# A change to a kernel

A Trainium2 kernel in raw Bass. Each change is traced through the code before it is run; then its result is given, and at the end why.

## The kernel

This version passes the check below. Parts that the changes do not touch are left out, as marked.

~~~python
from contextlib import ExitStack
import concourse.bass as bass
from concourse import mybir
N, D, E, R, B = 3125, 64, 103125, 32, 30
LO, HI = 125, 25
P = 128
J = 4
GE = J * P
NG = -(-E // GE)
C = -(-NG // P)
GP = C * P
NPAIR = NG // 2
NQUAD = NG // 4
ONE = LO
W = 18
KW = W * HI
ND = N + 19
Q2 = 2
KW2 = Q2 * LO
ROUND = 12582912.0
FAR = -1048576.0
EPS = 1e-5
TOPVAL = 1024.0
TINY = 1e-30
RW = (R + 1) * D
KEYS, LOS, KEY2, ROWS = range(4)
def build(nc, x, src, dst, typ, w, b, basis, coeff, selfw, bias, out):
    fp32, i32 = mybir.dt.float32, mybir.dt.int32
    fp16 = mybir.dt.float16
    ALU, ACT, AX = mybir.AluOpType, mybir.ActivationFunctionType, mybir.AxisListType
    ctx = ExitStack()
    with ctx:
        def sb(name, shape, dt):
            return ctx.enter_context(nc.sbuf_tensor(name, shape, dt))
        def sem(name):
            return ctx.enter_context(nc.semaphore(name))
        rel_dram = nc.dram_tensor("rel_dram", (R, D, D), fp32, kind="Internal").ap()
        count_dram = nc.dram_tensor("count_dram", (HI, N), fp16, kind="Internal").ap()
        deg_dram = nc.dram_tensor("deg_dram", (N,), fp32, kind="Internal").ap()
        table = nc.dram_tensor("table", (N * R, D), fp32, kind="Internal").ap()
        adj = sb("adj", [P, HI, ND], fp16)
        adj_flat = adj[:, :, :].rearrange("p h n -> p (h n)")
        def inside(first_hi, words, dt=fp32):
            start = first_hi * ND
            return adj_flat[:, start:start + 2 * words].bitcast(dt)
        TM = C * GE
        TAIL = 12
        def tm(n, dt=fp32):
            start = 18 * ND + n * 2 * TM
            return adj_flat[:, start:start + 2 * TM].bitcast(dt)
        raw = [tm(n, i32) for n in range(3)]
        srcF, dstF, typF, hiF, keyF, key2F = (tm(n) for n in range(3, 9))
        eid = adj_flat[:, 18 * ND + 9 * 2 * TM:18 * ND + 9 * 2 * TM + 2 * GE].bitcast(fp32)
        basis_sb = inside(12, D * D)
        rel_sb = inside(15, D * D)
        oh2 = inside(0, 2 * J * KW2).rearrange("p (s j k) -> p s j k", s=2, j=J)
        got = inside(13, 4 * J * D).rearrange("p (s j d) -> p s j d", s=4, j=J)
        acc = inside(4, (HI + Q2) * D)
        y = inside(7, HI * D).rearrange("p (h d) -> p h d", h=HI)
        iota_2 = inside(9, KW2)
        y2 = inside(10, HI * D).rearrange("p (h d) -> p h d", h=HI)
        u0 = sb("u0", [P, 2 * RW], fp16)
        split1 = u0[:, 0:HI * 2 * D].rearrange("p (h d) -> p h d", h=HI)
        xT = u0[0:D, 0:2 * J * P * 2].bitcast(fp32).rearrange("p (s n) -> p s n", s=2)
        rel16 = u0[:, :].rearrange("p (k n) -> p k n", k=2)
        u1 = sb("u1", [P, 4 * J * GP], fp16)
        split2 = u1[:, 0:HI * 2 * D].rearrange("p (h d) -> p h d", h=HI)
        keys = u1[:, 0:2 * J * GP].bitcast(fp32).rearrange("p (j g) -> p j g", j=J)
        los = u1[:, 2 * J * GP:4 * J * GP].bitcast(fp32).rearrange("p (j g) -> p j g", j=J)
        head = u1[:, 0:2 * (2 * D + B + R)].bitcast(fp32)
        wt, wsb = head[0:D, 0:D], head[0:D, D:2 * D]
        cfsb, cft = head[0:R, 2 * D:2 * D + B], head[0:B, 2 * D + B:]
        key2 = sb("key2", [P, J, GP], fp32)
        rows = sb("rows", [P, J, GP], fp32)
        prop = sb("prop", [P, HI, D], fp32)
        xs = sb("xs", [P, HI, D], fp32)
        u2 = sb("u2", [P, 2 * J * (KW + P)], fp16)
        relF = u2[:, 0:2 * RW].bitcast(fp32)
        ohk = u2[:, 0:2 * J * KW].rearrange("p (s j k) -> p s j k", s=2, j=J)
        ohl = u2[:, 2 * J * KW:].rearrange("p (s j k) -> p s j k", s=2, j=J)
        stage = u2[:, 0:4 * 2 * 512].bitcast(fp32).rearrange("p (s n) -> p s n", s=4)
        iota_k = sb("iota_k", [P, KW], fp16)
        ident = sb("ident", [P, P], fp32)
        bvec = sb("bvec", [P, D], fp32)
        biasvec = sb("biasvec", [P, D], fp32)
        sm = sb("sm", [P, 6], fp32)
        sm2 = sb("sm2", [P, 6], fp32)
        tabl = sb("tabl", [D, GP], i32)
# ... lines 89 to 91 left out
        dinv = sb("dinv", [P, HI], fp32)
        dinv2 = sb("dinv2", [P, HI], fp32)
        rind = sb("rind", [P, HI], fp32)
        deg = sb("deg", [P, HI], fp32)
        u3 = sb("u3", [P, 7 * D], fp32)
        tmp = u3[:, 0:3 * D].rearrange("p (n d) -> p n d", n=3)
        x1 = u3[:, 3 * D:5 * D].rearrange("p (s d) -> p s d", s=2)
        x16 = u3[:, 5 * D:7 * D].bitcast(fp16).rearrange("p (s k d) -> p s k d", s=2, k=2)
        away4 = u0[:, 0:4 * J * LO].rearrange("p (s j k) -> p s j k", s=4, j=J)
        x1T = u2[:, 4 * 2 * 512:4 * 2 * 512 + 2 * P].rearrange("p (s n) -> p s n", s=2)
        ident16 = sb("ident16", [P, P], fp16)
        onesrow = sb("onesrow", [1, P], fp32)
        top = sb("top", [P, 2], fp32)
        one_top = sb("one_top", [1, 4], fp32)
        scales = sb("scales", [P, 4], fp32)
        dinv_s = sb("dinv_s", [P, HI], fp32)
        stats = sb("stats", [P, 6], fp32)
        mv = sb("mv", [P, 2], fp32)
        rstd = sb("rstd", [P, 2], fp32)
        idx = sb("idx", [P, 4, J], i32)
        count_part = split1[:, :, 0:HI]
        degp = u2[:, 0:2 * HI].bitcast(fp32)
        degh = u2[0:HI, 2 * HI:2 * HI + 2 * LO].bitcast(fp32)
        mean = inside(6, 2 * HI)[:, 0:HI]
        var = inside(6, 2 * HI)[:, HI:]
        epsv = sb("epsv", [P, 1], fp32)
        ps = ctx.enter_context(nc.psum_tensor("ps", [P, 8, 512], fp32))
# ... lines 119 to 121 left out
        s_x, s_small, s_basis, s_self, s_rel, s_relw, s_bias = (sem(n) for n in ("s_x", "s_small", "s_basis", "s_self", "s_rel", "s_relw", "s_bias"))
        s_c0, s_ident, s_const, s_eid = (sem(n) for n in ("s_c0", "s_ident", "s_const", "s_eid"))
        s_head, s_wt, s_relps, s_relsb, s_xT, s_xTs, s_xw, s_xws = (sem(n) for n in ("s_head", "s_wt", "s_relps", "s_relsb", "s_xT", "s_xTs", "s_xw", "s_xws"))
        d_step = sem("d_step")
        s_keysF, s_keyT, s_keysb, s_rowT, s_rows, s_zero = (sem(n) for n in ("s_keysF", "s_keyT", "s_keysb", "s_rowT", "s_rows", "s_zero"))
        key_ready, win_done, win_free = (sem(n) for n in ("key_ready", "win_done", "win_free"))
        s_deg, s_prop, s_hop, s_hopfree, s_split2, s_var, s_std = (sem(n) for n in ("s_deg", "s_prop", "s_hop", "s_hopfree", "s_split2", "s_var", "s_std"))
        s_x1, s_x1ps, s_x1T, s_y, s_ysb, s_selfps, s_selfsb = (sem(n) for n in ("s_x1", "s_x1ps", "s_x1T", "s_y", "s_ysb", "s_selfps", "s_selfsb"))
        s_yout = [sem(f"s_yout{i}") for i in range(4)]
        s_adjfree, s_accz, slot_taken = sem("s_adjfree"), sem("s_accz"), sem("slot_taken")
        oh2_ready, msg_done, msg_free, idx_ready = (sem(n) for n in ("oh2_ready", "msg_done", "msg_free", "idx_ready"))
        s_got = [sem(f"s_got{i}") for i in range(4)]
        s_cnt, s_degp, lo_ready, s_away, s_lo1 = (sem(n) for n in ("s_cnt", "s_degp", "lo_ready", "s_away", "s_lo1"))
        s_id16, s_rel16, s_top, s_topT, s_onetop, s_scale = (sem(n) for n in ("s_id16", "s_rel16", "s_top", "s_topT", "s_onetop", "s_scale"))
        s_fv, s_fs, s_fin, s_out = sem("s_fv"), sem("s_fs"), sem("s_fin"), sem("s_out")
        block = ctx.enter_context(nc.Block())
        FULL = E // GE
        TOP = FULL - P
        LAST = E - FULL * GE
        @block.sync
        def _(sp):
            sp.wait_ge(s_pad, 3)
            for a, r, s in ((dst, raw[1], s_dst), (src, raw[0], s_src), (typ, raw[2], s_typ)):
                v = r.rearrange("p (c e) -> p c e", c=C)
                sp.dma_start(v[:, 0, :], a[0:P * GE].rearrange("(p e) -> p e", p=P)).then_inc(s, 16)
                sp.dma_start(v[0:TOP, 1, :], a[P * GE:FULL * GE].rearrange("(p e) -> p e", e=GE)).then_inc(s, 16)
                sp.dma_start(v[TOP:TOP + 1, 1, 0:LAST], a[FULL * GE:E].rearrange("(p e) -> p e", p=1)).then_inc(s, 16)
            sp.wait_ge(s_relsb, 8)
            sp.dma_start(rel_dram.rearrange("r i o -> r (i o)"), rel_sb[0:R, :]).then_inc(s_relw, 16)
            sp.wait_ge(s_relw, 16)
            sp.wait_ge(s_prop, 1)
            sp.dma_start(count_dram[None, :, :], adj[ONE:ONE + 1, :, 0:N]).then_inc(s_cnt, 16)
            sp.wait_ge(s_cnt, 16)
            sp.dma_start(count_part[0:LO], count_dram.rearrange("h (p m) -> p h m", p=LO)).then_inc(s_cnt, 16)
            sp.wait_ge(s_degp, 1)
            sp.dma_start(deg_dram.rearrange("(p m) -> p m", p=LO), degp[0:LO, :]).then_inc(s_cnt, 16)
            sp.wait_ge(s_cnt, 48)
            sp.dma_start(degh, deg_dram.rearrange("(h l) -> h l", l=LO)).then_inc(s_cnt, 16)
            sp.wait_ge(s_deg, 1)
            for half in (relF[0:D], relF[D:2 * D]):
                sp.dma_start(half[:, 0:R * D].rearrange("i (r o) -> i r o", r=R), rel_dram.rearrange("r i o -> i r o")).then_inc(s_rel, 16)
                sp.dma_start(half[:, R * D:(R + 1) * D], selfw).then_inc(s_rel, 16)
            tv = table.rearrange("(n r) d -> n (r d)", r=R)
            for q in range(HI):
                for c in range(4):
                    sp.wait_ge(s_ysb, 4 * q + c + 1)
                    sp.dma_start(tv[q * LO:(q + 1) * LO, c * 512:(c + 1) * 512], stage[0:LO, c, :]).then_inc(s_yout[c], 16)
            sp.wait_ge(s_fin, 1)
            sp.dma_start(out.rearrange("(h l) d -> l h d", l=LO), y[0:LO, :, :]).then_inc(s_out, 16)
            sp.wait_ge(s_out, 16)
        @block.gpsimd
        def _(pool):
            pool.memset(raw[0], 0).then_inc(s_pad, 1)
            pool.memset(raw[1], N - 1).then_inc(s_pad, 1)
            pool.memset(raw[2], 0).then_inc(s_pad, 1)
            pool.memset(ident[:], 0.0).then_inc(s_c0, 1)
            pool.wait_ge(s_c0, 1)
            pool.affine_select(out=ident[:], in_=ident[:], compare_op=ALU.not_equal, fill=1.0, base=0,
                               pattern=[[-1, P]], channel_multiplier=1).then_inc(s_ident, 1)
            pool.iota(eid, [[1, GE]], base=P * GE - E, channel_multiplier=GE,
                      allow_small_or_imprecise_dtypes=True).then_inc(s_eid, 1)
            pool.iota(iota_k[:], [[1, KW]], base=0, channel_multiplier=0, allow_small_or_imprecise_dtypes=True).then_inc(s_const, 1)
            pool.memset(onesrow[:], 1.0).then_inc(s_c0, 1)
            pool.memset(ohl, 0.0).then_inc(s_c0, 1)
            pool.wait_ge(s_c0, 3)
            pool.memset(ohl[:, :, :, ONE:ONE + 1], 1.0).then_inc(s_lo1, 1)
            pool.nop().then_inc(s_const, 1)
            pool.memset(epsv[:], EPS).then_inc(s_const, 1)
            pool.memset(inside(0, TAIL * ND // 2), 0.0).then_inc(s_zero, 1)
            pool.wait_ge(s_keyT, 8)
            pool.wait_ge(s_relw, 16)
            pool.memset(inside(TAIL, 5 * ND // 2), 0.0).then_inc(s_zero, 1)
            pool.wait_ge(s_rows, 1)
            m2 = pool.value_load(passes[0:1, 1:2], min_val=1, max_val=N)
            for c in range(4):
                pool.wait_ge(s_yout[c], 16 * HI)
            pool.iota(iota_2, [[1, KW2]], base=0, channel_multiplier=0, allow_small_or_imprecise_dtypes=True).then_inc(s_const, 1)
            with pool.Fori(0, m2) as v:
                def gather(g, s):
                    pool.wait_ge(idx_ready, v * NG + g + 1)
                    pool.sem_inc(slot_taken, 1)
                    for j in range(J):
                        pool.indirect_dma_start(got[:, s, j, :], None, table,
                                                bass.IndirectOffsetOnAxis(ap=idx[:, s, j:j + 1], axis=0)).then_inc(s_got[s], 16)
                with pool.Fori(0, NQUAD) as i:
                    for s in range(4):
                        gather(i * 4 + s, s)
                for s in range(2):
                    gather(NQUAD * 4 + s, s)
        @block.scalar
        def _(act):
            act.dma_start(wsb, w).then_inc(s_small, 16)
            act.dma_start(cfsb, coeff).then_inc(s_small, 16)
            act.dma_start(xs[0:LO, :, :], x.rearrange("(h l) d -> l h d", l=LO)).then_inc(s_x, 16)
            act.dma_start(basis_sb[0:B, :], basis.rearrange("b i o -> b (i o)")).then_inc(s_basis, 16)
            act.dma_start(bvec[:], b[None, :].to_broadcast([P, D])).then_inc(s_bias, 16)
            act.dma_start(biasvec[:], bias[None, :].to_broadcast([P, D])).then_inc(s_bias, 16)
            act.wait_ge(s_head, 2)
            act.copy(wt, ps[0:D, 0, 0:D]).then_inc(s_wt, 1)
            act.copy(cft, ps[0:B, 1, 0:R]).then_inc(s_wt, 1)
            for k in range(8):
                act.wait_ge(s_relps, k + 1)
                act.copy(rel_sb[0:R, k * 512:(k + 1) * 512], ps[0:R, 2 + k % 2, :]).then_inc(s_relsb, 1)
            for k in range(7):
                n = min(4, HI - 4 * k)
                act.wait_ge(s_xT, k + 1)
                if k >= 2:
                    act.wait_ge(s_xw, k - 1)
                act.copy(xT[:, k % 2, 0:n * LO], ps[0:D, 4 + k % 2, 0:n * LO]).then_inc(s_xTs, 1)
                act.wait_ge(s_xw, k + 1)
                act.copy(prop[0:LO, 4 * k:4 * k + n, :], ps[0:LO, 6 + k % 2, 0:n * D].rearrange("p (n d) -> p n d", n=n)).then_inc(s_xws, 1)
            act.wait_ge(s_rows, 1)
# ... lines 234 to 238 left out
            with act.Fori(0, m1) as v:
                def distance(g, s):
                    act.wait_ge(lo_ready, v * NG + g + 1)
                    for j in range(J):
                        last = act.activation(away4[:, s, j, :], iota_k[:, 0:LO], ACT.Abs, bias=los[:, j, bass.ds(g, 1)])
                    last.then_inc(s_away, 1)
                def one_hot(g, s):
                    act.wait_ge(s_away, v * NG + g + 1)
                    act.wait_ge(win_done, v * NG + g + 1)
                    act.activation(ohl[:, s % 2, :, 0:LO], away4[:, s, :, :], ACT.Relu, scale=-1.0, bias=1.0).then_inc(lo_ready, 1)
                distance(0, 0)
                with act.Fori(0, NQUAD) as i:
                    for s in range(4):
# ... lines 252 to 256 left out
            act.wait_ge(s_var, 1)
            act.wait_ge(s_const, 3)
            act.activation(dinv[:], deg[:], ACT.Sqrt).then_inc(s_std, 1)
            for q in range(HI):
                act.wait_ge(s_var, q + 2)
                act.activation(rstd[0:LO, q % 2:q % 2 + 1], mv[0:LO, 1:2], ACT.Sqrt, bias=epsv[0:LO, :]).then_inc(s_std, 1)
                act.wait_ge(s_x1ps, q + 1)
                act.copy(x1T[:, q % 2, 0:LO], ps16[:, 0:LO]).then_inc(s_x1T, 1)
                for c in range(4):
                    act.wait_ge(s_y, 4 * q + c + 1)
                    if q >= 1:
                        act.wait_ge(s_yout[c], 16 * q)
# ... lines 269 to 272 left out
                def number(g, s):
                    act.wait_ge(msg_done, v * NG + g + 1)
                    act.copy(idx[:, s, :], rows[:, :, bass.ds(g, 1)].rearrange("p j o -> p (j o)")).then_inc(idx_ready, 1)
                with act.Fori(0, NQUAD) as i:
                    for s in range(4):
                        number(i * 4 + s, s)
                for s in range(2):
                    number(NQUAD * 4 + s, s)
            act.wait_ge(s_fv, 1)
            act.activation(var[0:LO, :], var[0:LO, :], ACT.Sqrt, bias=epsv[0:LO, :], scale=1.0 / D).then_inc(s_fs, 1)
        @block.tensor
        def _(pe):
            pe.wait_ge(s_ident, 1)
# ... lines 286 to 291 left out
                if k >= 2:
                    pe.wait_ge(s_relsb, k - 1)
                pe.matmul(ps[0:R, 2 + k % 2, :], cft, basis_sb[0:B, k * 512:(k + 1) * 512], start=True, stop=True).then_inc(s_relps, 1)
            pe.wait_ge(s_x, 16)
            def x_transpose(k):
                n = min(4, HI - 4 * k)
                if k >= 2:
                    pe.wait_ge(s_xTs, k - 1)
                for m in range(n):
                    last = pe.transpose(ps[0:D, 4 + k % 2, m * LO:(m + 1) * LO], xs[0:LO, 4 * k + m, :], ident[0:LO, 0:LO])
                last.then_inc(s_xT, 1)
            x_transpose(0)
            for k in range(7):
                if k < 6:
                    x_transpose(k + 1)
# ... lines 307 to 310 left out
                for m in range(n):
                    last = pe.matmul(ps[0:LO, 6 + k % 2, m * D:(m + 1) * D], xT[:, k % 2, m * LO:(m + 1) * LO], wt, start=True, stop=True)
                last.then_inc(s_xw, 1)
            pe.wait_ge(s_xws, 7)
            def greatest(k):
                pe.wait_ge(s_top, k + 1)
                pe.transpose(ps[0:1, 2, 0:P], top[:, k:k + 1], ident[:]).then_inc(s_topT, 1)
                pe.wait_ge(s_onetop, k + 1)
                pe.matmul(ps[:, 2, 0:2], onesrow[:], one_top[0:1, 2 * k:2 * k + 2], start=True, stop=True).then_inc(s_topT, 1)
            pe.wait_ge(s_keysF, 1)
            for k in range(6):
                last = pe.transpose(ps[0:1, k // 4, (k % 4) * P:(k % 4 + 1) * P], sm[:, k:k + 1], ident[:])
            last.then_inc(s_rowT, 1)
            for k, (arr, need) in enumerate(((srcF, 2), (typF, 2), (keyF, 3), (key2F, 3))):
                pe.wait_ge(s_keysF, need)
                v = arr.rearrange("p (c j e) -> p c j e", c=C, j=J)
                for c in range(C):
                    t = 2 + (2 * k + c) % 6
                    if 2 * k + c >= 6:
                        pe.wait_ge(s_keysb, 1)
                    for j in range(J):
                        last = pe.transpose(ps[:, t, j * P:(j + 1) * P], v[:, c, j, :], ident[:])
                    last.then_inc(s_keyT, 1)
            pe.wait_ge(s_rows, 1)
            m1 = pe.value_load(passes[0:1, 0:1], min_val=1, max_val=N)
            pe.wait_ge(s_keysb, 4)
            pe.sem_inc(win_done, 2)
            with pe.Fori(0, m1) as v:
                with pe.Fori(0, NPAIR) as i:
                    for s in range(2):
                        pe.wait_ge(lo_ready, v * NG + i * 2 + s + 5)
                        pe.wait_ge(key_ready, v * NG + i * 2 + s + 1)
                        pe.wait_ge(win_free, v * NG + i * 2 + s + 1)
                        for j in range(J):
                            last = pe.matmul(ps[:, s, 0:KW], ohl[:, s, j, :], ohk[:, s, j, :], start=(j == 0), stop=(j == J - 1))
                        last.then_inc(win_done, 1)
            greatest(0)
            pe.wait_ge(s_scale, 1)
            pe.wait_ge(s_cnt, 64)
            pe.transpose(ps[0:LO, 2, 0:HI], degh, ident[0:HI, 0:HI]).then_inc(s_deg, 1)
            def hop(q, parts, n):
                if n >= 2:
                    pe.wait_ge(s_hopfree, n - 1)
                for h in range(HI):
                    last = pe.matmul(ps[0:LO, n % 2, 0:2 * D], adj[:, h, q * LO:(q + 1) * LO], parts[:, h, :], start=(h == 0), stop=(h == HI - 1))
                last.then_inc(s_hop, 1)
# ... lines 357 to 360 left out
                    greatest(1)
            pe.wait_ge(s_split2, HI)
            hop(0, split2, HI)
            for q in range(HI):
                if q < HI - 1:
                    hop(q + 1, split2, HI + q + 1)
                if q == 0:
                    pe.wait_ge(s_rel16, 1)
                if q == 0:
                    pe.wait_ge(s_id16, 1)
                pe.wait_ge(s_x1, q + 1)
                pe.transpose(ps16[:, 0:LO], x16[0:LO, q % 2, :, :].rearrange("p t d -> p (t d)"), ident16[0:LO, 0:LO]).then_inc(s_x1ps, 1)
                pe.wait_ge(s_x1T, q + 1)
                for c in range(4):
                    if q >= 1:
                        pe.wait_ge(s_ysb, 4 * (q - 1) + c + 1)
# ... lines 377 to 405 left out
        def _(dve):
            steps = [0]
            def step(ins):
                steps[0] += 1
                ins.then_inc(d_step, 1)
                dve.wait_ge(d_step, steps[0])
            def chunked(a, c):
                return a.rearrange("p (c e) -> p c e", c=C)[:, c, :]
# ... lines 414 to 453 left out
            for k, to in enumerate((los, rows, keys, key2)):
                for c in range(C):
                    dve.wait_ge(s_keyT, 2 * k + c + 1)
                    last = dve.tensor_copy(to[:, :, c * P:(c + 1) * P],
                                           ps[:, 2 + (2 * k + c) % 6, :].rearrange("p (j n) -> p j n", j=J))
                step(last)
                dve.nop().then_inc(s_keysb, 1)
            dve.wait_ge(s_relw, 16)
            dve.memset(inside(TAIL + 5, 4 * ND), 0.0).then_inc(s_zero, 1)
            m1 = dve.value_load(passes[0:1, 0:1], min_val=1, max_val=N)
            dve.wait_ge(s_const, 3)
            dve.wait_ge(s_zero, 3)
            dve.sem_inc(win_free, 2)
            with dve.Fori(0, m1) as v:
                def one_hots(g, s):
                    for j in range(J):
                        last = dve.tensor_scalar(ohk[:, s, j, :], iota_k[:], keys[:, j, bass.ds(g, 1)], None, ALU.is_equal)
                    last.then_inc(key_ready, 1)
                def add_window(g, s, done):
                    base = dve.value_load(bases[0:1, bass.ds(g, 1)], min_val=0, max_val=N)
                    dve.wait_ge(win_done, done + 2)
                    dve.wait_ge(win_free, done + 1)
                    a = adj[:, :, bass.ds(base, W)]
                    dve.tensor_tensor(a, a, ps[:, s, 0:KW].rearrange("p (n h) -> p h n", h=HI), ALU.add).then_inc(win_free, 1)
# ... lines 478 to 492 left out
            def magnitude(k, of, want):
                step(dve.tensor_reduce(top[:, k:k + 1] if want == P else top[0:want, k:k + 1], of, axis=AX.XY if len(of.shape) == 3 else AX.X, op=ALU.max, apply_absolute_value=True))
                dve.nop().then_inc(s_top, 1)
            def scale(k):
                dve.wait_ge(s_topT, 2 * k + 1)
                a, c = one_top[0:1, 2 * k:2 * k + 1], one_top[0:1, 2 * k + 1:2 * k + 2]
                step(dve.tensor_reduce(a, ps[0:1, 2, 0:P], axis=AX.X, op=ALU.max))
                step(dve.tensor_scalar(c, a, TINY, 1.0 / TOPVAL, ALU.max, ALU.mult))
                step(dve.reciprocal(a, c))
                dve.nop().then_inc(s_onetop, 1)
                dve.wait_ge(s_topT, 2 * k + 2)
                step(dve.tensor_copy(scales[:, 2 * k:2 * k + 2], ps[:, 2, 0:2]))
                dve.nop().then_inc(s_scale, 1)
# ... lines 506 to 513 left out
            dve.memset(split1, 0.0)
            step(dve.memset(split2, 0.0))
            dve.wait_ge(s_deg, 1)
            dve.tensor_scalar(rind[0:LO, :], ps[0:LO, 2, 0:HI], 1.0, None, ALU.max)
            step(dve.tensor_scalar(deg[0:LO, :], ps[0:LO, 2, 0:HI], 1.0, None, ALU.add))
            dve.nop().then_inc(s_var, 1)
            step(dve.reciprocal(rind[0:LO, :], rind[0:LO, :]))
            dve.wait_ge(s_std, 1)
            step(dve.reciprocal(dinv[:], dinv[:]))
            dve.tensor_tensor(dinv2[:], dinv[:], dinv[:], ALU.mult)
            dve.tensor_scalar(dinv_s[:], dinv[:], scales[:, 1:2], None, ALU.mult)
            def over_blocks(a):
                return a[0:LO, :, None].to_broadcast([LO, HI, D])
            def two_parts(to, of):
                step(dve.tensor_copy(to(0), of))
                step(dve.tensor_tensor(to(1), of, to(0), ALU.subtract))
# ... lines 530 to 533 left out
            def hop_sum(n):
                dve.wait_ge(s_hop, n + 1)
                step(dve.tensor_reduce(tmp[0:LO, 0, :], ps[0:LO, n % 2, 0:2 * D].rearrange("p (k d) -> p d k", k=2), axis=AX.X, op=ALU.add))
                dve.nop().then_inc(s_hopfree, 1)
# ... lines 538 to 553 left out
            def self_part(q):
                step(dve.tensor_tensor(xs[0:LO, q, :], x1[0:LO, q % 2, :], biasvec[0:LO, :], ALU.add))
                dve.wait_ge(s_selfps, q + 1)
                dve.scalar_tensor_tensor(xs[0:LO, q, :], ps[0:LO, 7, 0:D], scales[0:LO, 3:4], xs[0:LO, q, :], ALU.mult, ALU.add).then_inc(s_selfsb, 1)
            for q in range(HI):
                hop_sum(HI + q)
                step(dve.scalar_tensor_tensor(tmp[0:LO, 0, :], tmp[0:LO, 0, :], dinv_s[0:LO, q:q + 1], prop[0:LO, q, :], ALU.mult, ALU.add))
                step(dve.scalar_tensor_tensor(tmp[0:LO, 1, :], tmp[0:LO, 0, :], 0.0, xs[0:LO, q, :], ALU.max, ALU.add))
                step(dve.bn_stats(stats[0:LO, :], tmp[0:LO, 1, :]))
                dve.bn_aggr(mv[0:LO, :], stats[0:LO, :]).then_inc(s_var, 1)
                dve.wait_ge(s_std, q + 2)
                step(dve.reciprocal(rstd[0:LO, q % 2:q % 2 + 1], rstd[0:LO, q % 2:q % 2 + 1]))
                step(dve.tensor_scalar(x1[0:LO, q % 2, :], tmp[0:LO, 1, :], mv[0:LO, 0:1], rstd[0:LO, q % 2:q % 2 + 1], ALU.subtract, ALU.mult))
                if q >= 2:
                    dve.wait_ge(s_x1ps, q - 1)
                two_parts(lambda k: x16[0:LO, q % 2, k, :], x1[0:LO, q % 2, :])
                dve.nop().then_inc(s_x1, 1)
                if q >= 1:
                    self_part(q - 1)
            self_part(HI - 1)
            m2 = dve.value_load(passes[0:1, 1:2], min_val=1, max_val=N)
            dve.memset(acc, 0.0).then_inc(s_accz, 1)
            dve.wait_ge(s_const, 4)
            dve.wait_ge(s_accz, 1)
            dve.sem_inc(msg_free, 2)
            with dve.Fori(0, m2) as v:
                def one_hots2(g, s, n):
                    dve.wait_ge(msg_done, n + 2)
                    dve.tensor_tensor(oh2[:, s, :, :], iota_2[:, None, :].to_broadcast([P, J, KW2]),
                                      key2[:, :, bass.ds(g, 1)].to_broadcast([P, J, KW2]), ALU.is_equal).then_inc(oh2_ready, 1)
                def add_message(g, s, done):
                    col = dve.value_load(columns[0:1, bass.ds(g, 1)], min_val=0, max_val=HI * D)
                    dve.wait_ge(msg_done, done + 4)
                    dve.wait_ge(msg_free, done + 1)
                    a = acc[0:LO, bass.ds(col, Q2 * D)].rearrange("p (q d) -> p q d", q=Q2)
                    dve.tensor_tensor(a, a, ps[0:LO, 2 * s:2 * s + 2, 0:D], ALU.add).then_inc(msg_free, 1)
# ... lines 590 to 598 left out
                add_message(NG - 1, 1, v * NG + NG)
                dve.tensor_scalar(key2[:], key2[:], -float(KW2), None, ALU.add).then_inc(s_accz, 1)
                dve.tensor_scalar(columns, columns, float(Q2 * D), float(HI * D), ALU.add, ALU.min).then_inc(s_accz, 1)
                dve.wait_ge(s_accz, v * 2 + 3)
            a3 = acc[0:LO, 0:HI * D].rearrange("p (h d) -> p h d", h=HI)
            yv, y2v = y[0:LO], y2[0:LO]
            step(dve.tensor_tensor(yv, a3, rind[0:LO, :, None].to_broadcast([LO, HI, D]), ALU.mult))
            step(dve.tensor_tensor(yv, yv, xs[0:LO], ALU.add))
            step(dve.tensor_reduce(mean[0:LO, :], yv, axis=AX.X, op=ALU.add))
            step(dve.tensor_scalar(mean[0:LO, :], mean[0:LO, :], 1.0 / D, None, ALU.mult))
            step(dve.tensor_tensor(yv, yv, mean[0:LO, :, None].to_broadcast([LO, HI, D]), ALU.subtract))
            step(dve.tensor_tensor(y2v, yv, yv, ALU.mult))
            step(dve.tensor_reduce(var[0:LO, :], y2v, axis=AX.X, op=ALU.add))
            dve.nop().then_inc(s_fv, 1)
            dve.wait_ge(s_fs, 1)
            step(dve.reciprocal(var[0:LO, :], var[0:LO, :]))
            step(dve.tensor_tensor(yv, yv, var[0:LO, :, None].to_broadcast([LO, HI, D]), ALU.mult))
            dve.nop().then_inc(s_fin, 1)
_INS = ['x', 'src', 'dst', 'edge_type_32', 'L0_gnn_W', 'L0_gnn_b', 'L1_gnn_basis', 'L1_gnn_coeff', 'L1_gnn_self_weight', 'L1_gnn_bias']
def kernel(**inputs):
    import numpy as _np
    import concourse.bacc as _bacc
    from concourse import mybir as _mybir
    from concourse.bass_utils import run_bass_kernel_spmd as _run
    nc = _bacc.Bacc("TRN2", target_bir_lowering=False, num_devices=1)
    arrays, args = {}, []
    for name in _INS:
        a = _np.ascontiguousarray(inputs[name])
        arrays[f"in_{name}"] = a
        args.append(nc.dram_tensor(f"in_{name}", a.shape, _mybir.dt.from_np(a.dtype), kind="ExternalInput").ap())
    out = nc.dram_tensor("out", (N, D), _mybir.dt.float32, kind="ExternalOutput").ap()
    build(nc, *args, out)
    r = _run(nc, [arrays], core_ids=[0])
    return r.results[0]["out"]
~~~

## The check

Each version is built for the chip and then run in the instruction-level simulator with its race detector on. The run must end, and the outputs must be finite and agree with the reference within bounds. A version can fail by a data race, a semaphore race, a deadlock, NaN or inf, wrong values, a read of memory that it has not written, or a refusal by the build. The simulator fills memory that was never written with NaN and refuses most reads of bytes that still belong to an earlier tile. The race detector takes semaphore waits and drains, with what follows from them, as order. Queue order serves between TensorE's matmuls and transposes, except in the row-tile case below; on another engine it does not order a compute instruction's write after an earlier compute instruction's read, whatever the distance. It also counts as data races, when nothing orders them, two engines on one PSUM bank and 32-partition quadrant, reads included; two matmuls from different row tiles of one tiling mode into one bank and quadrant; and two Pool instructions in which different Q7 cores both read or both write the same 16 partitions, the cores being counted from each operand's start partition. A wait on an engine's compute instruction covers its earlier compute instructions. Most reads of SBUF or PSUM bytes last written under another tensor's name are refused, padding included.

## Change 1, to the kernel above

~~~diff
--- before.py
+++ after.py
@@ -22,6 +22,7 @@
 EPS = 1e-5
 TOPVAL = 1024.0
 TINY = 1e-30
+HALVES = ((0, HI // 2 + 1), (HI // 2 + 1, HI))
 RW = (R + 1) * D
 KEYS, LOS, KEY2, ROWS = range(4)
 def build(nc, x, src, dst, typ, w, b, basis, coeff, selfw, bias, out):
@@ -49,8 +50,14 @@
             start = 18 * ND + n * 2 * TM
             return adj_flat[:, start:start + 2 * TM].bitcast(dt)
         raw = [tm(n, i32) for n in range(3)]
-        srcF, dstF, typF, hiF, keyF, key2F = (tm(n) for n in range(3, 9))
+        srcF, typF, keyF, key2F, hiF, dstF = (tm(n) for n in range(3, 9))
         eid = adj_flat[:, 18 * ND + 9 * 2 * TM:18 * ND + 9 * 2 * TM + 2 * GE].bitcast(fp32)
+        LISTS = 18 * ND + 3 * 2 * TM
+        zero_first = adj_flat[:, 0:TAIL * ND].bitcast(fp32)
+        zero_weights = adj_flat[:, TAIL * ND:18 * ND].bitcast(fp32)
+        zero_raw = adj_flat[:, 18 * ND:LISTS].bitcast(fp32)
+        zero_rest = adj_flat[:, LISTS + 4 * 2 * TM:HI * ND].bitcast(fp32)
+        zero_lists = [adj_flat[:, LISTS + k * 4 * TM:LISTS + (k + 1) * 4 * TM].bitcast(fp32) for k in range(2)]
         basis_sb = inside(12, D * D)
         rel_sb = inside(15, D * D)
         oh2 = inside(0, 2 * J * KW2).rearrange("p (s j k) -> p s j k", s=2, j=J)
@@ -67,22 +74,21 @@
         split2 = u1[:, 0:HI * 2 * D].rearrange("p (h d) -> p h d", h=HI)
         keys = u1[:, 0:2 * J * GP].bitcast(fp32).rearrange("p (j g) -> p j g", j=J)
         los = u1[:, 2 * J * GP:4 * J * GP].bitcast(fp32).rearrange("p (j g) -> p j g", j=J)
-        head = u1[:, 0:2 * (2 * D + B + R)].bitcast(fp32)
+        head = sb("head", [P, 2 * D + B + R], fp32)
+        bvec, biasvec = head[:, 0:D], head[:, D:2 * D]
         wt, wsb = head[0:D, 0:D], head[0:D, D:2 * D]
         cfsb, cft = head[0:R, 2 * D:2 * D + B], head[0:B, 2 * D + B:]
         key2 = sb("key2", [P, J, GP], fp32)
         rows = sb("rows", [P, J, GP], fp32)
         prop = sb("prop", [P, HI, D], fp32)
         xs = sb("xs", [P, HI, D], fp32)
-        u2 = sb("u2", [P, 2 * J * (KW + P)], fp16)
+        u2 = sb("u2", [P, 2 * J * KW + 4 * J * P], fp16)
         relF = u2[:, 0:2 * RW].bitcast(fp32)
         ohk = u2[:, 0:2 * J * KW].rearrange("p (s j k) -> p s j k", s=2, j=J)
-        ohl = u2[:, 2 * J * KW:].rearrange("p (s j k) -> p s j k", s=2, j=J)
+        ohl = u2[:, 2 * J * KW:].rearrange("p (s j k) -> p s j k", s=4, j=J)
         stage = u2[:, 0:4 * 2 * 512].bitcast(fp32).rearrange("p (s n) -> p s n", s=4)
         iota_k = sb("iota_k", [P, KW], fp16)
         ident = sb("ident", [P, P], fp32)
-        bvec = sb("bvec", [P, D], fp32)
-        biasvec = sb("biasvec", [P, D], fp32)
         sm = sb("sm", [P, 6], fp32)
         sm2 = sb("sm2", [P, 6], fp32)
         tabl = sb("tabl", [D, GP], i32)
@@ -92,6 +98,7 @@
         dinv = sb("dinv", [P, HI], fp32)
         dinv2 = sb("dinv2", [P, HI], fp32)
         rind = sb("rind", [P, HI], fp32)
+        divisor = sb("divisor", [P, HI], fp32)
         deg = sb("deg", [P, HI], fp32)
         u3 = sb("u3", [P, 7 * D], fp32)
         tmp = u3[:, 0:3 * D].rearrange("p (n d) -> p n d", n=3)
@@ -100,13 +107,13 @@
         away4 = u0[:, 0:4 * J * LO].rearrange("p (s j k) -> p s j k", s=4, j=J)
         x1T = u2[:, 4 * 2 * 512:4 * 2 * 512 + 2 * P].rearrange("p (s n) -> p s n", s=2)
         ident16 = sb("ident16", [P, P], fp16)
-        onesrow = sb("onesrow", [1, P], fp32)
+        onesrow = u3[0:1, 3 * D:3 * D + P]
         top = sb("top", [P, 2], fp32)
         one_top = sb("one_top", [1, 4], fp32)
         scales = sb("scales", [P, 4], fp32)
         dinv_s = sb("dinv_s", [P, HI], fp32)
         stats = sb("stats", [P, 6], fp32)
-        mv = sb("mv", [P, 2], fp32)
+        mv = sb("mv", [P, 4], fp32)
         rstd = sb("rstd", [P, 2], fp32)
         idx = sb("idx", [P, 4, J], i32)
         count_part = split1[:, :, 0:HI]
@@ -133,7 +140,7 @@
         s_got = [sem(f"s_got{i}") for i in range(4)]
         s_cnt, s_degp, lo_ready, s_away, s_lo1 = (sem(n) for n in ("s_cnt", "s_degp", "lo_ready", "s_away", "s_lo1"))
         s_id16, s_rel16, s_top, s_topT, s_onetop, s_scale = (sem(n) for n in ("s_id16", "s_rel16", "s_top", "s_topT", "s_onetop", "s_scale"))
-        s_fv, s_fs, s_fin, s_out = sem("s_fv"), sem("s_fs"), sem("s_fin"), sem("s_out")
+        s_fd, s_fv, s_fs, s_fin, s_out = sem("s_fd"), sem("s_fv"), sem("s_fs"), sem("s_fin"), sem("s_out")
         block = ctx.enter_context(nc.Block())
         FULL = E // GE
         TOP = FULL - P
@@ -149,6 +156,9 @@
             sp.wait_ge(s_relsb, 8)
             sp.dma_start(rel_dram.rearrange("r i o -> r (i o)"), rel_sb[0:R, :]).then_inc(s_relw, 16)
             sp.wait_ge(s_relw, 16)
+            sp.wait_ge(s_xw, 7)
+            sp.dma_start(bvec, b[None, :].to_broadcast([P, D])).then_inc(s_bias, 16)
+            sp.dma_start(biasvec, bias[None, :].to_broadcast([P, D])).then_inc(s_bias, 16)
             sp.wait_ge(s_prop, 1)
             sp.dma_start(count_dram[None, :, :], adj[ONE:ONE + 1, :, 0:N]).then_inc(s_cnt, 16)
             sp.wait_ge(s_cnt, 16)
@@ -166,9 +176,10 @@
                 for c in range(4):
                     sp.wait_ge(s_ysb, 4 * q + c + 1)
                     sp.dma_start(tv[q * LO:(q + 1) * LO, c * 512:(c + 1) * 512], stage[0:LO, c, :]).then_inc(s_yout[c], 16)
-            sp.wait_ge(s_fin, 1)
-            sp.dma_start(out.rearrange("(h l) d -> l h d", l=LO), y[0:LO, :, :]).then_inc(s_out, 16)
-            sp.wait_ge(s_out, 16)
+            for k, h in enumerate(HALVES):
+                sp.wait_ge(s_fin, k + 1)
+                sp.dma_start(out.rearrange("(h l) d -> l h d", l=LO)[:, h[0]:h[1], :], y[0:LO, h[0]:h[1], :]).then_inc(s_out, 16)
+            sp.wait_ge(s_out, 32)
         @block.gpsimd
         def _(pool):
             pool.memset(raw[0], 0).then_inc(s_pad, 1)
@@ -181,16 +192,20 @@
             pool.iota(eid, [[1, GE]], base=P * GE - E, channel_multiplier=GE,
                       allow_small_or_imprecise_dtypes=True).then_inc(s_eid, 1)
             pool.iota(iota_k[:], [[1, KW]], base=0, channel_multiplier=0, allow_small_or_imprecise_dtypes=True).then_inc(s_const, 1)
-            pool.memset(onesrow[:], 1.0).then_inc(s_c0, 1)
+            pool.memset(onesrow, 1.0).then_inc(s_c0, 1)
             pool.memset(ohl, 0.0).then_inc(s_c0, 1)
             pool.wait_ge(s_c0, 3)
             pool.memset(ohl[:, :, :, ONE:ONE + 1], 1.0).then_inc(s_lo1, 1)
             pool.nop().then_inc(s_const, 1)
             pool.memset(epsv[:], EPS).then_inc(s_const, 1)
-            pool.memset(inside(0, TAIL * ND // 2), 0.0).then_inc(s_zero, 1)
-            pool.wait_ge(s_keyT, 8)
+            pool.memset(zero_first, 0.0).then_inc(s_zero, 1)
             pool.wait_ge(s_relw, 16)
-            pool.memset(inside(TAIL, 5 * ND // 2), 0.0).then_inc(s_zero, 1)
+            pool.memset(zero_weights, 0.0).then_inc(s_zero, 1)
+            pool.wait_ge(s_keysF, 3)
+            pool.memset(zero_raw, 0.0).then_inc(s_zero, 1)
+            pool.memset(zero_rest, 0.0).then_inc(s_zero, 1)
+            pool.wait_ge(s_keyT, 4)
+            pool.memset(zero_lists[0], 0.0).then_inc(s_zero, 1)
             pool.wait_ge(s_rows, 1)
             m2 = pool.value_load(passes[0:1, 1:2], min_val=1, max_val=N)
             for c in range(4):
@@ -214,20 +229,24 @@
             act.dma_start(cfsb, coeff).then_inc(s_small, 16)
             act.dma_start(xs[0:LO, :, :], x.rearrange("(h l) d -> l h d", l=LO)).then_inc(s_x, 16)
             act.dma_start(basis_sb[0:B, :], basis.rearrange("b i o -> b (i o)")).then_inc(s_basis, 16)
-            act.dma_start(bvec[:], b[None, :].to_broadcast([P, D])).then_inc(s_bias, 16)
-            act.dma_start(biasvec[:], bias[None, :].to_broadcast([P, D])).then_inc(s_bias, 16)
             act.wait_ge(s_head, 2)
             act.copy(wt, ps[0:D, 0, 0:D]).then_inc(s_wt, 1)
             act.copy(cft, ps[0:B, 1, 0:R]).then_inc(s_wt, 1)
             for k in range(8):
                 act.wait_ge(s_relps, k + 1)
                 act.copy(rel_sb[0:R, k * 512:(k + 1) * 512], ps[0:R, 2 + k % 2, :]).then_inc(s_relsb, 1)
-            for k in range(7):
+            def x_copy(k):
                 n = min(4, HI - 4 * k)
                 act.wait_ge(s_xT, k + 1)
                 if k >= 2:
                     act.wait_ge(s_xw, k - 1)
-                act.copy(xT[:, k % 2, 0:n * LO], ps[0:D, 4 + k % 2, 0:n * LO]).then_inc(s_xTs, 1)
+                act.copy(xT[:, k % 2, 0:n * LO], ps[0:D, k % 2, 0:n * LO]).then_inc(s_xTs, 1)
+            for k in range(7):
+                n = min(4, HI - 4 * k)
+                if k == 0:
+                    x_copy(0)
+                if k < 6:
+                    x_copy(k + 1)
                 act.wait_ge(s_xw, k + 1)
                 act.copy(prop[0:LO, 4 * k:4 * k + n, :], ps[0:LO, 6 + k % 2, 0:n * D].rearrange("p (n d) -> p n d", n=n)).then_inc(s_xws, 1)
             act.wait_ge(s_rows, 1)
@@ -245,7 +264,7 @@
                 def one_hot(g, s):
                     act.wait_ge(s_away, v * NG + g + 1)
                     act.wait_ge(win_done, v * NG + g + 1)
-                    act.activation(ohl[:, s % 2, :, 0:LO], away4[:, s, :, :], ACT.Relu, scale=-1.0, bias=1.0).then_inc(lo_ready, 1)
+                    act.activation(ohl[:, s, :, 0:LO], away4[:, s, :, :], ACT.Relu, scale=-1.0, bias=1.0).then_inc(lo_ready, 1)
                 distance(0, 0)
                 with act.Fori(0, NQUAD) as i:
                     for s in range(4):
@@ -257,11 +276,15 @@
             act.wait_ge(s_var, 1)
             act.wait_ge(s_const, 3)
             act.activation(dinv[:], deg[:], ACT.Sqrt).then_inc(s_std, 1)
+            def deviation(q):
+                act.wait_ge(s_var, q + 2)
+                act.activation(rstd[0:LO, q % 2:q % 2 + 1], mv[0:LO, 2 * (q % 2) + 1:2 * (q % 2) + 2], ACT.Sqrt, bias=epsv[0:LO, :]).then_inc(s_std, 1)
+            deviation(0)
             for q in range(HI):
-                act.wait_ge(s_var, q + 2)
-                act.activation(rstd[0:LO, q % 2:q % 2 + 1], mv[0:LO, 1:2], ACT.Sqrt, bias=epsv[0:LO, :]).then_inc(s_std, 1)
                 act.wait_ge(s_x1ps, q + 1)
                 act.copy(x1T[:, q % 2, 0:LO], ps16[:, 0:LO]).then_inc(s_x1T, 1)
+                if q < HI - 1:
+                    deviation(q + 1)
                 for c in range(4):
                     act.wait_ge(s_y, 4 * q + c + 1)
                     if q >= 1:
@@ -278,8 +301,18 @@
                         number(i * 4 + s, s)
                 for s in range(2):
                     number(NQUAD * 4 + s, s)
-            act.wait_ge(s_fv, 1)
-            act.activation(var[0:LO, :], var[0:LO, :], ACT.Sqrt, bias=epsv[0:LO, :], scale=1.0 / D).then_inc(s_fs, 1)
+            def squares(k):
+                h = HALVES[k]
+                act.wait_ge(s_fv, k + 1)
+                act.activation(y2[0:LO, h[0]:h[1], :], y[0:LO, h[0]:h[1], :], ACT.Square).then_inc(s_fs, 1)
+            def deviations(k):
+                g = var[0:LO, HALVES[k][0]:HALVES[k][1]]
+                act.wait_ge(s_fv, 3 + k)
+                act.activation(g, g, ACT.Sqrt, bias=epsv[0:LO, :], scale=1.0 / D).then_inc(s_fd, 1)
+            squares(0)
+            squares(1)
+            deviations(0)
+            deviations(1)
         @block.tensor
         def _(pe):
             pe.wait_ge(s_ident, 1)
@@ -292,14 +325,35 @@
                 if k >= 2:
                     pe.wait_ge(s_relsb, k - 1)
                 pe.matmul(ps[0:R, 2 + k % 2, :], cft, basis_sb[0:B, k * 512:(k + 1) * 512], start=True, stop=True).then_inc(s_relps, 1)
+            pe.wait_ge(s_relsb, 8)
+            def greatest(k):
+                pe.wait_ge(s_top, k + 1)
+                pe.transpose(ps[0:1, 2, 0:P], top[:, k:k + 1], ident[:]).then_inc(s_topT, 1)
+                pe.wait_ge(s_onetop, k + 1)
+                pe.matmul(ps[:, 2, 0:2], onesrow, one_top[0:1, 2 * k:2 * k + 2], start=True, stop=True).then_inc(s_topT, 1)
+            pe.wait_ge(s_keysF, 1)
+            for k in range(6):
+                last = pe.transpose(ps[0:1, k // 4, (k % 4) * P:(k % 4 + 1) * P], sm[:, k:k + 1], ident[:])
+            last.then_inc(s_rowT, 1)
+            for k, (arr, need) in enumerate(((srcF, 2), (typF, 2), (keyF, 3), (key2F, 3))):
+                pe.wait_ge(s_keysF, need)
+                v = arr.rearrange("p (c j e) -> p c j e", c=C, j=J)
+                for c in range(C):
+                    t = 2 + (2 * k + c) % 4
+                    if 2 * k + c >= 4 and c == 0:
+                        pe.wait_ge(s_keysb, k - 1)
+                    for j in range(J):
+                        last = pe.transpose(ps[:, t, j * P:(j + 1) * P], v[:, c, j, :], ident[:])
+                    last.then_inc(s_keyT, 1)
             pe.wait_ge(s_x, 16)
             def x_transpose(k):
                 n = min(4, HI - 4 * k)
                 if k >= 2:
                     pe.wait_ge(s_xTs, k - 1)
                 for m in range(n):
-                    last = pe.transpose(ps[0:D, 4 + k % 2, m * LO:(m + 1) * LO], xs[0:LO, 4 * k + m, :], ident[0:LO, 0:LO])
+                    last = pe.transpose(ps[0:D, k % 2, m * LO:(m + 1) * LO], xs[0:LO, 4 * k + m, :], ident[0:LO, 0:LO])
                 last.then_inc(s_xT, 1)
+            pe.wait_ge(s_rows, 1)
             x_transpose(0)
             for k in range(7):
                 if k < 6:
@@ -311,39 +365,24 @@
                 for m in range(n):
                     last = pe.matmul(ps[0:LO, 6 + k % 2, m * D:(m + 1) * D], xT[:, k % 2, m * LO:(m + 1) * LO], wt, start=True, stop=True)
                 last.then_inc(s_xw, 1)
-            pe.wait_ge(s_xws, 7)
-            def greatest(k):
-                pe.wait_ge(s_top, k + 1)
-                pe.transpose(ps[0:1, 2, 0:P], top[:, k:k + 1], ident[:]).then_inc(s_topT, 1)
-                pe.wait_ge(s_onetop, k + 1)
-                pe.matmul(ps[:, 2, 0:2], onesrow[:], one_top[0:1, 2 * k:2 * k + 2], start=True, stop=True).then_inc(s_topT, 1)
-            pe.wait_ge(s_keysF, 1)
-            for k in range(6):
-                last = pe.transpose(ps[0:1, k // 4, (k % 4) * P:(k % 4 + 1) * P], sm[:, k:k + 1], ident[:])
-            last.then_inc(s_rowT, 1)
-            for k, (arr, need) in enumerate(((srcF, 2), (typF, 2), (keyF, 3), (key2F, 3))):
-                pe.wait_ge(s_keysF, need)
-                v = arr.rearrange("p (c j e) -> p c j e", c=C, j=J)
-                for c in range(C):
-                    t = 2 + (2 * k + c) % 6
-                    if 2 * k + c >= 6:
-                        pe.wait_ge(s_keysb, 1)
-                    for j in range(J):
-                        last = pe.transpose(ps[:, t, j * P:(j + 1) * P], v[:, c, j, :], ident[:])
-                    last.then_inc(s_keyT, 1)
             pe.wait_ge(s_rows, 1)
             m1 = pe.value_load(passes[0:1, 0:1], min_val=1, max_val=N)
             pe.wait_ge(s_keysb, 4)
-            pe.sem_inc(win_done, 2)
+            pe.sem_inc(win_done, 4)
             with pe.Fori(0, m1) as v:
-                with pe.Fori(0, NPAIR) as i:
-                    for s in range(2):
-                        pe.wait_ge(lo_ready, v * NG + i * 2 + s + 5)
-                        pe.wait_ge(key_ready, v * NG + i * 2 + s + 1)
-                        pe.wait_ge(win_free, v * NG + i * 2 + s + 1)
-                        for j in range(J):
-                            last = pe.matmul(ps[:, s, 0:KW], ohl[:, s, j, :], ohk[:, s, j, :], start=(j == 0), stop=(j == J - 1))
-                        last.then_inc(win_done, 1)
+                def window(g, s):
+                    o = s % 2
+                    pe.wait_ge(lo_ready, v * NG + g + 5)
+                    pe.wait_ge(key_ready, v * NG + g + 1)
+                    pe.wait_ge(win_free, v * NG + g + 1)
+                    for j in range(J):
+                        last = pe.matmul(ps[:, o, 0:KW], ohl[:, s, j, :], ohk[:, o, j, :], start=(j == 0), stop=(j == J - 1))
+                    last.then_inc(win_done, 1)
+                with pe.Fori(0, NQUAD) as i:
+                    for s in range(4):
+                        window(i * 4 + s, s)
+                for s in range(2):
+                    window(NQUAD * 4 + s, s)
             greatest(0)
             pe.wait_ge(s_scale, 1)
             pe.wait_ge(s_cnt, 64)
@@ -361,15 +400,16 @@
                     greatest(1)
             pe.wait_ge(s_split2, HI)
             hop(0, split2, HI)
+            hop(1, split2, HI + 1)
             for q in range(HI):
-                if q < HI - 1:
-                    hop(q + 1, split2, HI + q + 1)
                 if q == 0:
                     pe.wait_ge(s_rel16, 1)
                 if q == 0:
                     pe.wait_ge(s_id16, 1)
                 pe.wait_ge(s_x1, q + 1)
                 pe.transpose(ps16[:, 0:LO], x16[0:LO, q % 2, :, :].rearrange("p t d -> p (t d)"), ident16[0:LO, 0:LO]).then_inc(s_x1ps, 1)
+                if q < HI - 2:
+                    hop(q + 2, split2, HI + q + 2)
                 pe.wait_ge(s_x1T, q + 1)
                 for c in range(4):
                     if q >= 1:
@@ -455,14 +495,13 @@
                 for c in range(C):
                     dve.wait_ge(s_keyT, 2 * k + c + 1)
                     last = dve.tensor_copy(to[:, :, c * P:(c + 1) * P],
-                                           ps[:, 2 + (2 * k + c) % 6, :].rearrange("p (j n) -> p j n", j=J))
+                                           ps[:, 2 + (2 * k + c) % 4, :].rearrange("p (j n) -> p j n", j=J))
                 step(last)
                 dve.nop().then_inc(s_keysb, 1)
-            dve.wait_ge(s_relw, 16)
-            dve.memset(inside(TAIL + 5, 4 * ND), 0.0).then_inc(s_zero, 1)
+            dve.memset(zero_lists[1], 0.0).then_inc(s_zero, 1)
             m1 = dve.value_load(passes[0:1, 0:1], min_val=1, max_val=N)
             dve.wait_ge(s_const, 3)
-            dve.wait_ge(s_zero, 3)
+            dve.wait_ge(s_zero, 6)
             dve.sem_inc(win_free, 2)
             with dve.Fori(0, m1) as v:
                 def one_hots(g, s):
@@ -471,7 +510,7 @@
                     last.then_inc(key_ready, 1)
                 def add_window(g, s, done):
                     base = dve.value_load(bases[0:1, bass.ds(g, 1)], min_val=0, max_val=N)
-                    dve.wait_ge(win_done, done + 2)
+                    dve.wait_ge(win_done, done + 4)
                     dve.wait_ge(win_free, done + 1)
                     a = adj[:, :, bass.ds(base, W)]
                     dve.tensor_tensor(a, a, ps[:, s, 0:KW].rearrange("p (n h) -> p h n", h=HI), ALU.add).then_inc(win_free, 1)
@@ -514,10 +553,10 @@
             dve.memset(split1, 0.0)
             step(dve.memset(split2, 0.0))
             dve.wait_ge(s_deg, 1)
-            dve.tensor_scalar(rind[0:LO, :], ps[0:LO, 2, 0:HI], 1.0, None, ALU.max)
+            step(dve.tensor_scalar(divisor[0:LO, :], ps[0:LO, 2, 0:HI], 1.0, None, ALU.max))
             step(dve.tensor_scalar(deg[0:LO, :], ps[0:LO, 2, 0:HI], 1.0, None, ALU.add))
             dve.nop().then_inc(s_var, 1)
-            step(dve.reciprocal(rind[0:LO, :], rind[0:LO, :]))
+            step(dve.reciprocal(rind[0:LO, :], divisor[0:LO, :]))
             dve.wait_ge(s_std, 1)
             step(dve.reciprocal(dinv[:], dinv[:]))
             dve.tensor_tensor(dinv2[:], dinv[:], dinv[:], ALU.mult)
@@ -560,10 +599,10 @@
                 step(dve.scalar_tensor_tensor(tmp[0:LO, 0, :], tmp[0:LO, 0, :], dinv_s[0:LO, q:q + 1], prop[0:LO, q, :], ALU.mult, ALU.add))
                 step(dve.scalar_tensor_tensor(tmp[0:LO, 1, :], tmp[0:LO, 0, :], 0.0, xs[0:LO, q, :], ALU.max, ALU.add))
                 step(dve.bn_stats(stats[0:LO, :], tmp[0:LO, 1, :]))
-                dve.bn_aggr(mv[0:LO, :], stats[0:LO, :]).then_inc(s_var, 1)
+                dve.bn_aggr(mv[0:LO, 2 * (q % 2):2 * (q % 2) + 2], stats[0:LO, :]).then_inc(s_var, 1)
                 dve.wait_ge(s_std, q + 2)
                 step(dve.reciprocal(rstd[0:LO, q % 2:q % 2 + 1], rstd[0:LO, q % 2:q % 2 + 1]))
-                step(dve.tensor_scalar(x1[0:LO, q % 2, :], tmp[0:LO, 1, :], mv[0:LO, 0:1], rstd[0:LO, q % 2:q % 2 + 1], ALU.subtract, ALU.mult))
+                step(dve.tensor_scalar(x1[0:LO, q % 2, :], tmp[0:LO, 1, :], mv[0:LO, 2 * (q % 2):2 * (q % 2) + 1], rstd[0:LO, q % 2:q % 2 + 1], ALU.subtract, ALU.mult))
                 if q >= 2:
                     dve.wait_ge(s_x1ps, q - 1)
                 two_parts(lambda k: x16[0:LO, q % 2, k, :], x1[0:LO, q % 2, :])
@@ -572,9 +611,11 @@
                     self_part(q - 1)
             self_part(HI - 1)
             m2 = dve.value_load(passes[0:1, 1:2], min_val=1, max_val=N)
-            dve.memset(acc, 0.0).then_inc(s_accz, 1)
+            a3 = acc[0:LO, 0:HI * D].rearrange("p (h d) -> p h d", h=HI)
+            dve.memset(acc[:, HI * D:], 0.0).then_inc(s_accz, 1)
+            dve.tensor_tensor(a3, xs[0:LO], over_blocks(divisor), ALU.mult).then_inc(s_accz, 1)
+            dve.wait_ge(s_accz, 2)
             dve.wait_ge(s_const, 4)
-            dve.wait_ge(s_accz, 1)
             dve.sem_inc(msg_free, 2)
             with dve.Fori(0, m2) as v:
                 def one_hots2(g, s, n):
@@ -599,21 +640,28 @@
                 add_message(NG - 1, 1, v * NG + NG)
                 dve.tensor_scalar(key2[:], key2[:], -float(KW2), None, ALU.add).then_inc(s_accz, 1)
                 dve.tensor_scalar(columns, columns, float(Q2 * D), float(HI * D), ALU.add, ALU.min).then_inc(s_accz, 1)
-                dve.wait_ge(s_accz, v * 2 + 3)
-            a3 = acc[0:LO, 0:HI * D].rearrange("p (h d) -> p h d", h=HI)
-            yv, y2v = y[0:LO], y2[0:LO]
-            step(dve.tensor_tensor(yv, a3, rind[0:LO, :, None].to_broadcast([LO, HI, D]), ALU.mult))
-            step(dve.tensor_tensor(yv, yv, xs[0:LO], ALU.add))
-            step(dve.tensor_reduce(mean[0:LO, :], yv, axis=AX.X, op=ALU.add))
-            step(dve.tensor_scalar(mean[0:LO, :], mean[0:LO, :], 1.0 / D, None, ALU.mult))
-            step(dve.tensor_tensor(yv, yv, mean[0:LO, :, None].to_broadcast([LO, HI, D]), ALU.subtract))
-            step(dve.tensor_tensor(y2v, yv, yv, ALU.mult))
-            step(dve.tensor_reduce(var[0:LO, :], y2v, axis=AX.X, op=ALU.add))
-            dve.nop().then_inc(s_fv, 1)
-            dve.wait_ge(s_fs, 1)
-            step(dve.reciprocal(var[0:LO, :], var[0:LO, :]))
-            step(dve.tensor_tensor(yv, yv, var[0:LO, :, None].to_broadcast([LO, HI, D]), ALU.mult))
-            dve.nop().then_inc(s_fin, 1)
+                dve.wait_ge(s_accz, v * 2 + 4)
+            def over(a, h):
+                return a[0:LO, h[0]:h[1], None].to_broadcast([LO, h[1] - h[0], D])
+            for h in HALVES:
+                yh, m = y[0:LO, h[0]:h[1], :], mean[0:LO, h[0]:h[1]]
+                step(dve.tensor_reduce(m, a3[:, h[0]:h[1], :], axis=AX.X, op=ALU.add))
+                step(dve.tensor_scalar(m, m, 1.0 / D, None, ALU.mult))
+                step(dve.tensor_tensor(yh, a3[:, h[0]:h[1], :], over(mean, h), ALU.subtract))
+                dve.nop().then_inc(s_fv, 1)
+            for k, h in enumerate(HALVES):
+                g, rd = var[0:LO, h[0]:h[1]], rind[0:LO, h[0]:h[1]]
+                dve.wait_ge(s_fs, k + 1)
+                step(dve.tensor_reduce(g, y2[0:LO, h[0]:h[1], :], axis=AX.X, op=ALU.add))
+                step(dve.tensor_tensor(g, g, rd, ALU.mult))
+                step(dve.tensor_tensor(g, g, rd, ALU.mult))
+                dve.nop().then_inc(s_fv, 1)
+                dve.wait_ge(s_fd, k + 1)
+                step(dve.reciprocal(g, g))
+                step(dve.tensor_tensor(g, g, rd, ALU.mult))
+                yh = y[0:LO, h[0]:h[1], :]
+                step(dve.tensor_tensor(yh, yh, over(var, h), ALU.mult))
+                dve.nop().then_inc(s_fin, 1)
 _INS = ['x', 'src', 'dst', 'edge_type_32', 'L0_gnn_W', 'L0_gnn_b', 'L1_gnn_basis', 'L1_gnn_coeff', 'L1_gnn_self_weight', 'L1_gnn_bias']
 def kernel(**inputs):
     import numpy as _np
~~~

### Trace

1. Hunks in order.
- HALVES = ((0,13),(13,25)) is added.
- The lists in `adj_flat` are reordered to srcF, typF, keyF, key2F, hiF, dstF, and zeroing views are added.
- `head` becomes its own tensor, and bvec/biasvec are views of it.
- `ohl` grows to 4 slots and `u2` with it. `divisor` is new, `onesrow` moves into u3, `mv` has 4 columns, and s_fd is new.
- SP: the bias loads move here behind s_xw 7, and the output is stored in halves.
- Pool: five zeroings replace two.
- ACT: x copies are issued one ahead from banks 0/1, `ohl` is indexed by s, deviations run ahead, and a two-half tail is added.
- PE: key transposes precede the x phase and use banks 2-5, win_done is preset to 4, and hops run two ahead.
- DVE: key copies use four banks, s_zero is 6, win_done is done+4, mv is double-buffered, acc is seeded from xs*divisor, and the tail is in halves.

2. Zeroing coverage. ND=3144, NG=202, C=2, TM=1024, LISTS=56592+6144=62736. The views cover 0..37728, 37728..56592, 56592..62736, 62736..66832, 66832..70928 and 70928..78600, without a gap. Pool gives 5 increments and DVE 1, matching `wait_ge(s_zero, 6)`. zero_weights follows s_relw 16, so rel_sb has been read. zero_lists[0] follows s_keyT 4, which covers both tiles of srcF and typF. zero_lists[1] follows DVE's wait for s_keyT 8. zero_raw and zero_rest rest on s_keysF 3; DVE's reads of raw, hiF and dstF are in left-out lines.

3. Key transposes in four banks. k=0 uses banks 2,3 and k=1 uses 4,5. k=2 waits for s_keysb 1 and k=3 for s_keysb 2, so the `los` and `rows` copies have emptied those banks. The new `pe.wait_ge(s_relsb, 8)` protects banks 2 and 3 from ACT's relation copies. No cycle appears: DVE's copy k=0 needs only s_keyT 1 and 2.

4. x phase. x_transpose(2) writes bank 0 after s_xTs 1, so x_copy(0) has read it. x_copy(2) overwrites xT slot 0 after s_xw 1. At k=6, matmul 6 needs x_copy(6), which ACT issued before waiting for xw 6. Banks 0/1 held the sm rows, and s_rows stands before x_transpose(0); its increment is left out. The removed s_xws 7 guarded banks 6/7, and their next use follows windows that wait for lo_ready from ACT, behind the prop copies.

5. Does the bias load destroy wt too early? `sp.wait_ge(s_xw, 7)` covers all seven groups of matmuls that read wt. Does onesrow survive? It shares bytes with x1, first printed as written after hop_sum(HI). PE issues hop HI after greatest(1), and s_hop covers greatest(1). Some DVE lines between are left out.

6. Windows. The preset is 4, and one_hot(g) waits for g+1, meaning windows through g-4 are done, which is the previous user of slot g%4. g=0..3 pass on the preset and g=4 needs window 0. The last, g=201 in slot 1, needs window 197, also slot 1. Across passes, 202 mod 4 = 2: for v=1, g=0 the wait 203 covers windows through 198, yet slot 0 was last read by window 200. This bites only when m1 is at least 2. Input order and m1's value are not printed; 33 edges per node on average and groups of 512 suggest about 16 nodes against W=18, so one pass is plausible. The point remains a possibility only.

7. DVE side of windows: add_window waits for done+4, the same meaning as before with the preset raised by 2. PE's win_free test g+1 against preset 2 frees bank g%2 after add g-2. The printed lines agree.

8. Layer tail on ACT/PE. deviation(q+1) needs DVE's bn_aggr q+1, which needs hop HI+q+1. That hop was issued in iteration q-1 (hop 1 before the loop), so there is no cycle. hop(q+2) needs hopfree HI+q+1, given before x1 q. For mv slot reuse at q+2, DVE has passed s_std q+2, so ACT has read it. Hops total 2 + 23 = 25.

9. The acc seed. The new lines are `dve.memset(acc[:, HI * D:], 0.0).then_inc(s_accz, 1)` and `dve.tensor_tensor(a3, xs[0:LO], over_blocks(divisor), ALU.mult)`. Who last writes xs? self_part(HI-1) ends with `dve.scalar_tensor_tensor(xs[0:LO, q, :], ...).then_inc(s_selfsb, 1)`, with no `step` and no DVE wait on s_selfsb. After it come only `m2 = dve.value_load(...)`, the memset with an increment, and the multiply. `dve.wait_ge(s_accz, 2)` stands after the multiply.

10. Is there another order for xs block 24? The last wait before that writer is s_selfps 25, which covers PE's input, not DVE's output. Blocks 0..23 are covered: self_part(24)'s `step` on its tensor_tensor follows self_part(23). So block q=24, written by the last instruction, is read by the multiply unordered. The Trainium skill says of VectorE that its pipeline flush does not make a same-engine read after a write safe, and that a semaphore is needed. It adds that one intervening op removed the stale read in measurement, and the memset is such an op, so values may come out right; but the detector counts waits and drains. No printed line makes value_load a drain. In the earlier version xs was first read after the message passes, whose s_accz waits covered it.

11. Arithmetic of the tail: (a3-mean)*rind/sqrt(sum(y²)*rind²/D+eps) equals the former normalisation. s_accz is 2+2 per pass, matching v*2+4. s_fv counts 1,2 for squares and 3,4 for deviations. The final multiply follows s_fs, so ACT has read y.

12. Space in bytes per partition. adj 157200, u0 8448, u1 8192, key2 and rows 8192, prop and xs 12800, u2 11296. iota_k 900, ident 512, head 760, sm and sm2 48, tabl 1024, five HI vectors 500, u3 1792, ident16 256. The remaining small tensors add 252. The sum is 212172 or a few bytes more, against about 208 KiB, plus lines 89-91 left out and any padding. It is tight, but fits on the printed allocations.

13. Ranking. The unordered read of xs block 24 happens on every run, whatever the pass counts. The cross-pass slot gap needs two passes, and space is a small risk at build. The forecast is a data race between the last self_part write and the acc seed on VectorE.

Verdict before the run: it fails with a data race (chance of passing: 9 in 100).

### Result

The version failed with a data race.

~~~text
RaceCondition: Single-core race (core 0)
READ(xs) without proper synchronization with prior op WRITE(xs) which is DVE instruction #1458, but this READ is only synchronized with DVE instructions through #1457.
Prior Instruction I-4651 : DVE TensorScalarPtr wait:S[s_selfps]>=25 out=[dt.float32@xs_set+1536:[[1600, 125], [1, 64]]] in=[dt.float32@ps_set+3584:[[4096, 125], [1, 64]], dt.float32@scales_set+3:[[4, 125], [1, 1]], dt.float32@xs_set+1536:[[1600, 125], [1, 64]]] op0=AluOpType.mult reverse0=False op1=AluOpType.add reverse1=False apply_transpose=False is_tensor_scalar_addr=False is_scalar_tensor_tensor=True is_tensor_tensor_scan=False negate_second_output=False  update:S[s_selfsb]++1
Current Instruction I-4662 : DVE TensorTensor out=[dt.float32@adj_set+6288:[[39300, 125], [1, 1600]]] in=[dt.float32@xs_set:[[1600, 125], [1, 1600]], dt.float32@divisor_set:[[25, 125], [1, 25], [0, 64]]] op=AluOpType.mult  update:S[s_accz]++1
~~~

## Trying a fix

Steps 9 and 10 of the trace found this: WRITE #1458 (I-4651, waiting s_selfps 25, at xs+1536, which is block 24) meets the multiply I-4662, ordered only through #1457. A wait on the intervening memset's s_accz increment covers every earlier VectorE instruction, so it supplies the missing order.

~~~diff
--- before.py
+++ after.py
@@ -614,4 +614,5 @@
             a3 = acc[0:LO, 0:HI * D].rearrange("p (h d) -> p h d", h=HI)
             dve.memset(acc[:, HI * D:], 0.0).then_inc(s_accz, 1)
+            dve.wait_ge(s_accz, 1)
             dve.tensor_tensor(a3, xs[0:LO], over_blocks(divisor), ALU.mult).then_inc(s_accz, 1)
             dve.wait_ge(s_accz, 2)
~~~

The memset alone brings s_accz to 1, so the added wait passes only after it and the xs write have completed, before the multiply issues. It cannot deadlock, and the later counts 2 and v*2+4 stay right. The run got past the build and the windows. What remains open is the message loop, its left-out lines and the halved tail, whose printed counts agree, with rounding from the seed a smaller risk. Chance of passing: 88 in 100.

The patched version passed the check.

The patched version passed, so the run bears out the cause. The wait cures the fault: the memset's completion covers the earlier `xs` write. It was not run on a chip. The rest of the change stays. A wait on the writer's own increment, `s_selfsb`, before the multiply would be another place, if no left-out line also increments it.

## Why change 1 failed

The deciding rule is the check's: on VectorE only waits and drains order accesses. Before the change, block 24 of `xs` was first read after the message passes, and the `s_accz` waits there covered the write.

Harm on a chip is not settled (not run): the Trainium skill measured stale reads between consecutive VectorE ops, removed by one intervening op. The memset intervenes, but that is a measurement, not a promise.

The trace in hindsight. The forecast before the first run was right. Steps 9 and 10 decided it: the bare `scalar_tensor_tensor`, block 24 as the uncovered one, and the wait placed after the multiply all hold.

Step 12 is false in "The remaining small tensors add 252": with `epsv`'s 4 bytes they add 256, so the printed sum is 212176, roughly 600 below about 212,800. The build succeeded, which closes the space doubt.

Step 6's second fault, one_hot(0) of a second pass being ordered only behind windows through 198 while window 200 last read slot 0, stands in the patched version too. The left-out ACT and DVE loop lines may order it, so it stays open.

Steps 2, 4, 5 and 7 leaned partly on left-out lines.

To carry over. When a change moves the first read of a buffer earlier on VectorE, find the buffer's last writer and check, before the new read, for a wait on the completion of that writer or of a later compute instruction of the writer's engine, or, if the writer is on VectorE too, for a drain between them; a wait placed after the read, or on that writer's input, does not order them.
